# A change to a kernel

A Trainium2 kernel in raw Bass. Each change is traced through the code before it is run; then its result is given, and at the end why.

## The inputs

From the reference program:

~~~python
kernel_name = 'mk_gnn_preln_d4_gnn_r8_636a00'
~~~

The reference program's inputs, by name, type and shape:

~~~text
x: float32 [6250, 128]
src: int32 [106250]
dst: int32 [106250]
edge_attr3_4x1: float32 [106250, 4, 1]
edge_type_64: int32 [106250]
edge_weight1: float32 [106250, 1]
L0_gnn_W_self0: float32 [128, 128]
L0_gnn_W_neigh0: float32 [128, 128]
L0_gnn_b0: float32 [128]
L0_gnn_W_self1: float32 [128, 128]
L0_gnn_W_neigh1: float32 [128, 128]
L0_gnn_b1: float32 [128]
L0_gnn_W_self2: float32 [128, 128]
L0_gnn_W_neigh2: float32 [128, 128]
L0_gnn_b2: float32 [128]
L1_gnn_coeffs_t: float32 [3]
L1_gnn_lin_weight: float32 [3, 128, 128]
L1_gnn_lin_bias: float32 [3, 128]
L1_gnn_att_src: float32 [3, 1, 4, 32]
L1_gnn_att_dst: float32 [3, 1, 4, 32]
L3_gnn_weight: float32 [16, 128, 128]
L3_gnn_w_comp: float32 [64, 16]
L3_gnn_h_bias: float32 [128]
L3_gnn_loop_weight: float32 [128, 128]
~~~

## The kernel

This version passes the check below. Parts that the changes do not touch are left out, as marked.

~~~python
from contextlib import ExitStack
import concourse.bass as bass
from concourse import mybir
F32 = mybir.dt.float32
BF16 = mybir.dt.bfloat16
I32 = mybir.dt.int32
ALU = mybir.AluOpType
ACT = mybir.ActivationFunctionType
AX = mybir.AxisListType.X
P = 128
NODES = 6250
FEAT = 128
HEADS = 4
HC = FEAT // HEADS
EDGES = 106250
RELS = 64
BASES = 16
COEFS = 3
BLOCKS = -(-NODES // P)
LAST = NODES - (BLOCKS - 1) * P
ROWS = BLOCKS * P
EP = 125
EC = EDGES // EP
CT = 10
CHUNKS = EC // CT
CU = 5
CI = CHUNKS // CU
CB = CT * BLOCKS
SU = 10
SI = EC // SU
UNROLL = 16
HALF = UNROLL // 2
MAX_TILES = (EDGES + BLOCKS * (P - 1)) // P
TILES = -(-MAX_TILES // UNROLL) * UNROLL
ITERS = TILES // UNROLL
RING = 4
W = 8
AUX = FEAT + HEADS
GB = 7
# ... lines 40 to 44 left out
assert EP * EC == EDGES and CI * CU * CT == EC and SI * SU == EC and GB * GI == BLOCKS
assert TILES % 8 == 0 and TILES // 8 <= P and CB <= 512
PASSES = ["sage0 F", "sage1 F", "sage2 F", "peak F", "share F", "gat F",
          "rk0 F", "rk0 R", "rk1 F", "rk1 R", "rk2 F", "rk2 R", "rk3 F", "rk3 R", "rel F"]
GATHERED = [p for p in PASSES if p != "share F"]
# ... lines 50 to 55 stand in the diff
    with ExitStack() as ctx:
        def sb(name, shape, dt=F32):
            return ctx.enter_context(nc.sbuf_tensor(name, shape, dt))
        def sem(name):
# ... lines 60 to 66 left out
        list_dram = {"F": dram("list_f", (P * TILES, W)), "R": dram("list_r", (P * TILES, W))}
        block_dram = {"F": dram("block_f", (TILES,), I32), "R": dram("block_r", (TILES,), I32)}
        X = sb("X", [P, BLOCKS, FEAT])
        H = sb("H", [P, BLOCKS, FEAT])
        work = sb("work", [P, BLOCKS * (FEAT + AUX)])
        K = work[:, 0:BLOCKS * FEAT].rearrange("p (b f) -> p b f", f=FEAT)
        ACC = work[:, BLOCKS * FEAT:].rearrange("p (b f) -> p b f", f=AUX)
        lists = {"F": sb("list_F", [P, TILES, W]), "R": sb("list_R", [P, TILES, W])}
        other = {"F": sb("other_F", [P, TILES]), "R": sb("other_R", [P, TILES])}
        block_of = {"F": sb("block_F", [1, TILES], I32), "R": sb("block_R", [1, TILES], I32)}
        rows = sb("rows", [P, UNROLL, AUX])
# ... lines 78 to 87 stand in the diff
        ones = sb("ones", [P, P], BF16)
        zeros = sb("zeros", [P, 512], BF16)
        w_pair = sb("w_pair", [P, 6, FEAT])
        bias = sb("bias", [P, 5, FEAT])
        a_src = sb("a_src", [P, FEAT])
        a_dst = sb("a_dst", [P, FEAT])
# ... lines 94 to 99 left out
        PEAK = sb("PEAK", [P, BLOCKS, HEADS])
        ADM = sb("ADM", [P, BLOCKS, 2 * HEADS])
        REC = sb("REC", [P, BLOCKS, HEADS])
        peak_tile = sb("peak_tile", [P, HEADS])
        turned_a = sb("turned_a", [P, GB, P])
        turned_b = sb("turned_b", [P, GB, P])
# ... lines 106 to 117 stand in the diff
        bases_sb = work[0:BASES, RELS * FEAT:RELS * FEAT + 4096].rearrange("b (i o) -> b i o", o=32)
        def place(at, n, dt=F32, p=EP):
            v = work[0:p, at:at + n]
            return v if dt == F32 else v.bitcast(dt)
        src_i, dst_i, type_i = (place(EC * k, EC, I32) for k in range(3))
        norm_f = place(EC * 3, EC)
        attr_f = place(EC * 4, EC * HEADS)
        hi_f = {"F": place(EC * 8, EC), "R": place(EC * 9, EC)}
# ... lines 126 to 145 stand in the diff
        x_loaded = sem("x_loaded")
        iotas = sem("iotas")
        consts = sem("consts")
# ... lines 149 to 154 left out
        blocks_ready = sem("blocks_ready")
        blocks_written = sem("blocks_written")
        blocks_loaded = sem("blocks_loaded")
        records_ready = sem("records_ready")
        staged = sem("staged")
        scattered = [sem(f"scattered{s}") for s in range(SU)]
        list_loaded = sem("list_loaded")
        step = sem("step")
# ... lines 163 to 168 left out
        tile_members = sem("tile_members")
        tile_scaled = sem("tile_scaled")
        summed = sem("summed")
        added = sem("added")
        diag_ready = sem("diag_ready")
        turned = sem("turned")
        turned_copied = sem("turned_copied")
# ... lines 176 to 195 left out
        go = sem("go")
# ... lines 197 to 209 left out
        def _(sp):
            for view, arr in ((src_i, src), (dst_i, dst), (type_i, edge_type)):
                sp.dma_start(view, arr.rearrange("(p c) -> p c", p=EP)).then_inc(raw_loaded, 16)
            sp.dma_start(norm_f, edge_weight.rearrange("(p c) o -> p (c o)", p=EP)).then_inc(raw_loaded, 16)
            sp.dma_start(attr_f, edge_attr.rearrange("(p c) h o -> p (c h o)", p=EP)).then_inc(raw_loaded, 16)
            sp.wait_ge(pads_ready, 2)
            for key in "FR":
                sp.dma_start(list_dram[key].rearrange("(p t) w -> p (t w)", p=P),
                             lists[key][:, :, :].rearrange("p t w -> p (t w)")).then_inc(pads_written, 16)
            sp.dma_start(X[:, 0:BLOCKS - 1, :], x[0:(BLOCKS - 1) * P, :].rearrange("(b p) f -> p b f", p=P)).then_inc(x_loaded, 16)
            sp.dma_start(X[0:LAST, BLOCKS - 1, :], x[(BLOCKS - 1) * P:NODES, :]).then_inc(x_loaded, 16)
            for k, key in enumerate("FR"):
                sp.wait_ge(blocks_ready, k + 1)
# ... lines 223 to 231 stand in the diff
            for name in TABLES:
                sp.wait_ge(table_ready, n + 1)
                rows_of = ACC[:, :, 0:FEAT] if name in ("rk1", "rk2", "rk3") else H[:, :, :]
                sp.dma_start(table.rearrange("(b p) f -> p b f", p=P), rows_of).then_inc(table_written, 16)
                n += 1
                if name == "gat":
# ... lines 238 to 243 stand in the diff
                else:
                    sp.wait_ge(rel_copied, 4 * q)
                sp.dma_start(bases_sb, rel_weight[:, :, q * 32:(q + 1) * 32]).then_inc(bases_loaded, 16)
            rel_rows = rel_table.rearrange("(b p r) f -> p b (r f)", p=P, r=RELS)
            for q in range(4):
                if q < 3:
                    sp.wait_ge(rel_staged, q + 1)
                    sp.dma_start(rel_rows[:, 0, q * SQ:(q + 1) * SQ], stage[:, q, :]).then_inc(rel_written[q], 16)
            sp.wait_ge(rel_staged, 4)
            sp.dma_start(rel_rows[:, 0, 3 * SQ:], stage[:, 0, :]).then_inc(rel_written[0], 16)
            with sp.Fori(0, (BLOCKS - 1) // 3) as i:
                for n in range(12):
                    sp.wait_ge(rel_staged, i * 12 + (5 + n))
                    sp.dma_start(rel_rows[:, bass.ds(i * 3 + (1 + n // 4), 1), (n % 4) * SQ:(n % 4 + 1) * SQ],
                                 stage[:, (n + 1) % 3, :]).then_inc(rel_written[(n + 1) % 3], 16)
            sp.wait_ge(result_ready, 1)
            sp.dma_start(out[0:(BLOCKS - 1) * P, :].rearrange("(b p) f -> p b f", p=P), X[:, 0:BLOCKS - 1, :]).then_inc(written, 16)
            sp.dma_start(out[(BLOCKS - 1) * P:NODES, :], X[0:LAST, BLOCKS - 1, :]).then_inc(written, 16)
            sp.wait_ge(written, 32)
        @block.gpsimd
        def _(pool):
# ... lines 265 to 279 stand in the diff
                with pool.Fori(0, ITERS) as i:
                    for s in range(UNROLL):
                        if s % HALF == 0:
                            pool.wait_ge(index_ready, i * 2 + (n0 // HALF + s // HALF + 1))
                            pool.sem_inc(go, 1)
                        pool.wait_ge(summed, i * UNROLL + (m0 + s + 1))
# ... lines 286 to 291 stand in the diff
                    table_at(pool, stage_name)
                    gathers(name, table, FEAT)
                elif stage_name == "peak":
                    pool.wait_ge(table_written, 16 * 5)
                    gathers(name, peak_table, HEADS)
                else:
# ... lines 298 to 303 stand in the diff
            loads += [(w_loop[:, :], loop_weight), (w_comp_t[:, :], w_comp.rearrange("r b -> b r")),
                      (coef[:, :], coeffs.partition_broadcast(P)), (bias[:, 4, :], h_bias.partition_broadcast(P))]
            loads += [(bias[:, n, :], b.partition_broadcast(P)) for n, b in enumerate((b0, b1, b2))]
            loads += [(turned_a[:, 0:COEFS, :], lin_weight.rearrange("b o i -> o b i")),
                      (turned_a[:, 3:3 + COEFS, :], lin_bias.rearrange("b o -> (b o)").partition_broadcast(P)),
                      (turned_b[:, 0:COEFS, :], att_src.rearrange("b q h c -> (b q h c)").partition_broadcast(P)),
                      (turned_b[:, 3:3 + COEFS, :], att_dst.rearrange("b q h c -> (b q h c)").partition_broadcast(P))]
# ... lines 311 to 333 stand in the diff
                key = name[-1]
                with act.Fori(0, ITERS) as i:
                    for h in range(2):
                        act.wait_ge(summed, i * UNROLL + (n0 + (h + 1) * HALF))
                        act.sem_inc(go, 1)
                        nc.scalar.copy(index[:, h * HALF:(h + 1) * HALF],
                                       lists[key][:, bass.ds(i * UNROLL + h * HALF, HALF), word]).then_inc(index_ready, 1)
# ... lines 341 to 343 left out
            def peak_pass():
                n0, g0 = tiles_before(PASSES, "peak F"), tiles_before(GATHERED, "peak F")
                def refill(i_from, h):
                    act.wait_ge(summed, i_from * UNROLL + (n0 + UNROLL + (h + 1) * HALF))
                    act.sem_inc(go, 1)
                    nc.scalar.copy(index[:, h * HALF:(h + 1) * HALF],
                                   lists["F"][:, bass.ds(i_from * UNROLL + UNROLL + h * HALF, HALF), 0]).then_inc(index_ready, 1)
# ... lines 351 to 360 stand in the diff
                                   lists["F"][:, h * HALF:(h + 1) * HALF, 0]).then_inc(index_ready, 1)
                with act.Fori(0, ITERS - 1) as i:
                    for s in range(UNROLL):
# ... lines 364 to 366 left out
                    refill(i, 1)
                for s in range(UNROLL):
                    diagonals(ITERS - 1, s)
# ... lines 370 to 384 stand in the diff
                    act.wait_ge(peak_consts, 1)
                    peak_pass()
                elif name == "share F":
                    share_pass()
                else:
                    if name == "rk0 F":
# ... lines 391 to 396 stand in the diff
                self.dve, self.n, self.reg, self.per = dve, 0, None, 0
            def __call__(self, ins, wait=True):
                self.n += 1
                ins.then_inc(step, 1)
                if wait:
                    self.dve.wait_ge(step, self.n if self.reg is None else self.reg * self.per + self.n)
            def enter(self, reg, per):
                self.reg, self.per, self.n0 = reg, per, self.n
# ... lines 405 to 409 left out
        def _(dve):
            v = nc.vector
            def move(into, of):
                return v.tensor_scalar(into, of, 1.0, None, ALU.mult)
            st = Steps(dve)
            dve.sem_inc(chunk_ranked, 2)
            dve.sem_inc(added, RING)
# ... lines 417 to 422 stand in the diff
            v.tensor_scalar(earlier[:, :], iota[:, :], part[:, 0:1], None, ALU.is_gt).then_inc(consts, 1)
            v.memset(ones[:, :], 1.0).then_inc(consts, 1)
            v.memset(zeros[:, :], 0.0).then_inc(consts, 1)
            st(v.memset(rows[:, :, :], 1.0), False)
            st(v.memset(X[:, BLOCKS - 1, :], 0.0), False)
            for key in "FR":
                st(v.memset(lists[key][:, :, :], 0.0))
                v.memset(lists[key][:, :, 2], -1.0).then_inc(pads_ready, 1)
# ... lines 431 to 444 left out
            def members(key, i, t, m0):
                dve.wait_ge(chunk_summed, i * CU + (m0 + t + 1))
                hi = hi_f[key][:, bass.ds(i * CU * CT + t * CT, CT)].unsqueeze(2).to_broadcast([EP, CT, BLOCKS])
                v.tensor_tensor(member_bf[:, t, :].rearrange("p (c b) -> p c b", b=BLOCKS), hi,
                                iota[0:EP, 0:BLOCKS].unsqueeze(1).to_broadcast([EP, CT, BLOCKS]),
                                ALU.is_equal).then_inc(chunk_members, 1)
            for k, key in enumerate("FR"):
# ... lines 452 to 476 left out
                with dve.Fori(0, CI) as i:
# ... lines 478 to 480 left out
                    for t in range(CU):
                        dve.wait_ge(chunk_summed, i * CU + (m0 + t + 1 + CU))
# ... lines 483 to 486 left out
                        dve.sem_inc(go, 1)
                        st(v.tensor_reduce(pos_f[:, bass.ds(i * CU * CT + t * CT, CT)], rank3, AX, ALU.add), False)
                        v.tensor_tensor(carry, carry, ps[:, 3 + t % 3, 0:BLOCKS], ALU.add).then_inc(chunk_ranked, 1)
                        dve.wait_ge(chunk_ranked, i * CU + (k * CHUNKS + t + 1 + 2))
# ... lines 491 to 494 left out
                v.scalar_tensor_tensor(out=to_row[key], in0=key_t, scalar=float(TILES), in1=to_row[key],
                                       op0=ALU.mult, op1=ALU.add).then_inc(records_ready, 1)
                dve.wait_ge(records_ready, k + 1)
            dve.wait_ge(weights_loaded, 16 * 17)
            for into, of in ((bias[:, 3, :], turned_a[:, 3:6, :]), (a_src[:, :], turned_b[:, 0:3, :]),
                             (a_dst[:, :], turned_b[:, 3:6, :]), (mean[:, 0, :], turned_a[:, 0:3, :])):
                st(v.tensor_scalar(into, of[:, 0, :], coef[:, 0:1], None, ALU.mult))
                for n in range(1, COEFS):
                    ins = v.scalar_tensor_tensor(out=into, in0=of[:, n, :], scalar=coef[:, n:n + 1], in1=into, op0=ALU.mult, op1=ALU.add)
                    if n == COEFS - 1:
                        ins.then_inc(gat_mixed, 1)
                    else:
                        st(ins)
# ... lines 508 to 527 stand in the diff
                st(v.tensor_tensor(K, H[:, :, :], H[:, :, :], ALU.mult))
                st(v.tensor_reduce(stat[:, 1, :], K, AX, ALU.add))
                v.tensor_scalar(stat[:, 1, :], stat[:, 1, :], 1.0 / FEAT, LN_EPS, ALU.mult, ALU.add).then_inc(variance, 1)
                dve.wait_ge(root, k + 1)
                st(v.reciprocal(stat[:, 3, :], stat[:, 2, :]))
                st(v.tensor_tensor(H[:, :, :], H[:, :, :], wide(stat[:, 3, :]), ALU.mult))
            def relu_to_table():
                v.tensor_scalar(H[:, :, :], H[:, :, :], 0.0, None, ALU.max).then_inc(table_ready, 1)
            def block_sums(name, width=FEAT, weights=None, aux=None, scale_by_weight=False):
                key = name[-1]
                n0, g0, a0 = tiles_before(PASSES, name), tiles_before(GATHERED, name), tiles_before(ACCUMULATED, name)
                with dve.Fori(0, ITERS) as i:
                    st.enter(i, (1 if weights == "attr" else 0) + (UNROLL if aux else 0))
                    blk = blocks_of_body(mybir.EngineType.DVE, key, i)
# ... lines 542 to 544 left out
                    for s in range(UNROLL + 2):
                        if s < UNROLL:
                            dve.wait_ge(summed, i * UNROLL + (n0 + s + UNROLL - RING + 1))
                            node = lists[key][:, bass.ds(i * UNROLL + s, 1), 2]
                            if scale_by_weight:
                                v.tensor_scalar(onehot[:, s % RING, :], iota[:, :], node, lists[key][:, bass.ds(i * UNROLL + s, 1), 7],
                                                ALU.is_equal, ALU.mult).then_inc(tile_members, 1)
                            else:
                                v.tensor_scalar(onehot[:, s % RING, :], iota[:, :], node, None, ALU.is_equal).then_inc(tile_members, 1)
                            if weights:
# ... lines 555 to 559 left out
                                v.tensor_tensor(scaled[:, s % RING, 0:FEAT].rearrange("p (h c) -> p h c", c=HC),
                                                rows[:, s, 0:FEAT].rearrange("p (h c) -> p h c", c=HC),
                                                w.unsqueeze(2).to_broadcast([P, HEADS, HC]), ALU.mult).then_inc(tile_scaled, 1)
                        if s >= 2:
                            q = s - 2
                            dve.wait_ge(summed, i * UNROLL + (n0 + q + UNROLL + 1))
                            dve.wait_ge(added, i * UNROLL + (a0 + q + RING))
                            at = ACC[:, bass.ds(blk[q], 1), 0:width].rearrange("p b f -> p (b f)")
                            v.tensor_tensor(at, at, ps[:, q % RING, 0:width], ALU.add).then_inc(added, 1)
                    st.leave(ITERS)
                dve.wait_ge(added, a0 + TILES + RING)
            def dense(k):
                pair = k < 3
                with dve.Fori(0, GI) as i:
# ... lines 574 to 576 left out
                    if pair:
                        st(hold, False)
                        v.tensor_tensor(mean[:, :, :], ACC[:, bass.ds(i * GB, GB), 0:FEAT],
                                        rdeg[:, bass.ds(i * GB, GB)].unsqueeze(2).to_broadcast([P, GB, FEAT]), ALU.mult).then_inc(dense_in, 1)
# ... lines 581 to 583 left out
                    ins = v.tensor_copy(turned_a[:, :, :].rearrange("p g f -> p (g f)"), ps[:, 0:2, :].rearrange("p k f -> p (k f)")[:, 0:GB * P])
                    if pair:
                        st(ins, False)
                        ins = v.tensor_copy(turned_b[:, :, :].rearrange("p g f -> p (g f)"), ps[:, 2:4, :].rearrange("p k f -> p (k f)")[:, 0:GB * P])
                    ins.then_inc(dense_copied, 1)
                    dve.wait_ge(dense_out, i + c)
                    hv = H[:, bass.ds(i * GB, GB), :]
                    st(v.tensor_tensor(hv, ps[:, 4:6, :].rearrange("p k f -> p (k f)")[:, 0:GB * P].rearrange("p (g f) -> p g f", f=FEAT),
                                       bias[:, k, :].unsqueeze(1).to_broadcast([P, GB, FEAT]), ALU.add))
                    if k < 2:
# ... lines 594 to 601 stand in the diff
                if k == 0:
                    st(v.tensor_scalar(rdeg[:, :], ACC[:, :, FEAT], 1.0, None, ALU.max))
                    st(v.reciprocal(rdeg[:, :], rdeg[:, :]))
                dve.wait_ge(table_written, 16 * (k + 1))
# ... lines 606 to 612 left out
            for vec, into in ((a_src, PEAK[:, :, :]), (a_dst, ADM[:, :, 0:HEADS])):
                st(v.tensor_tensor(K, H[:, :, :], vec[:, :].unsqueeze(1).to_broadcast([P, BLOCKS, FEAT]), ALU.mult))
                st(v.tensor_reduce(into, K.rearrange("p b (h c) -> p b h c", c=HC), AX, ALU.add))
            v.memset(peak_tile[:, 0:1], 0.0).then_inc(table_ready, 1)
            v.memset(peak_tile[:, 1:2], 0.0).then_inc(table_ready, 1)
            dve.wait_ge(table_ready, 5)
            st(v.memset(ADM[:, :, HEADS:], -BIG))
# ... lines 620 to 637 stand in the diff
                        at = ADM[:, bass.ds(blk[q], 1), HEADS:].rearrange("p b h -> p (b h)")
                        v.tensor_tensor(at, at, peak_tile[:, :], ALU.max).then_inc(added, 1)
                st.leave(ITERS)
            dve.wait_ge(added, a0 + TILES + RING)
            dve.wait_ge(table_written, 16 * 5)
            st(v.tensor_tensor(PEAK[:, :, :], ADM[:, :, HEADS:], ADM[:, :, 0:HEADS], ALU.add))
            st(v.scalar_tensor_tensor(out=ADM[:, :, HEADS:], in0=PEAK[:, :, :], scalar=SLOPE, in1=PEAK[:, :, :], op0=ALU.mult, op1=ALU.max))
# ... lines 645 to 654 stand in the diff
                dve.wait_ge(shares_exp, i + 1)
                st(v.tensor_tensor(alpha16[:, 0, :, :], share[:, bass.ds(i * UNROLL, UNROLL), :], adm16[:, :, 0:HEADS], ALU.add))
                st(v.scalar_tensor_tensor(out=alpha16[:, 1, :, :], in0=alpha16[:, 0, :, :], scalar=SLOPE, in1=alpha16[:, 0, :, :], op0=ALU.mult, op1=ALU.max))
                v.tensor_tensor(alpha16[:, 1, :, :], alpha16[:, 1, :, :], adm16[:, :, HEADS:], ALU.subtract).then_inc(shares_raw, 1)
# ... lines 659 to 670 left out
            st(v.tensor_tensor(X[:, :, :], X[:, :, :], H[:, :, :], ALU.add))
            for k in range(4):
                if k:
# ... lines 674 to 679 stand in the diff
                    st(v.tensor_scalar(REC[:, :, :], ACC[:, :, FEAT:AUX], TINY, None, ALU.max))
                    st(v.reciprocal(REC[:, :, :], REC[:, :, :]))
                for h in range(HEADS):
                    part_of = ACC[:, :, h * HC:(h + 1) * HC]
                    st(v.tensor_tensor(part_of, part_of, REC[:, :, h].unsqueeze(2).to_broadcast([P, BLOCKS, HC]), ALU.mult), h == HEADS - 1)
                st(v.scalar_tensor_tensor(out=X[:, :, :], in0=A, scalar=(0.125, 0.375, 0.375, 0.125)[k], in1=X[:, :, :], op0=ALU.mult, op1=ALU.add))
                if k == 0:
                    st(v.tensor_copy(K, A))
                    v.scalar_tensor_tensor(out=A, in0=A, scalar=1.0 / 3.0, in1=H[:, :, :], op0=ALU.mult, op1=ALU.add).then_inc(table_ready, 1)
                elif k == 1:
                    st(v.scalar_tensor_tensor(out=A, in0=K, scalar=-1.0 / 3.0, in1=A, op0=ALU.mult, op1=ALU.add))
                    st(v.scalar_tensor_tensor(out=K, in0=K, scalar=2.0 / 3.0, in1=A, op0=ALU.mult, op1=ALU.subtract))
                    v.tensor_tensor(A, A, H[:, :, :], ALU.add).then_inc(table_ready, 1)
                elif k == 2:
                    st(v.tensor_tensor(A, A, K, ALU.add))
                    v.tensor_tensor(A, A, H[:, :, :], ALU.add).then_inc(table_ready, 1)
            norm_relu(3)
            v.tensor_scalar(H[:, :, :], H[:, :, :], 0.0, None, ALU.max).then_inc(bases_free, 1)
            dve.wait_ge(bases_free, 1)
            with dve.Fori(0, GI) as i:
                st.enter(i, 0)
                move(held[:, :, :], H[:, bass.ds(i * GB, GB), :]).then_inc(dense_in, 1)
                dve.wait_ge(dense_turned, i + (7 * 4 + 1))
                move(H[:, bass.ds(i * GB, GB), :], ps[:, 0:2, :].rearrange("p k f -> p (k f)")[:, 0:GB * P].rearrange("p (g f) -> p g f", f=P)).then_inc(dense_copied, 1)
                st.leave(GI)
            for g in range(FEAT // 8):
                dve.wait_ge(rel_mixed, g + 1)
                v.tensor_copy(W_REL.rearrange("p (r o) -> p o r", o=FEAT)[:, g * 8:(g + 1) * 8, :],
                              ps[:, 6 + g % 2, :].rearrange("p (o r) -> p o r", r=RELS)).then_inc(rel_copied, 1)
            v.tensor_copy(held[:, 0, :], H[:, 0, :]).then_inc(block_held, 1)
            for u in range(4):
# ... lines 711 to 713 left out
                v.tensor_copy(stage[:, u % 3, :], ps[:, 4 * (u % 2):4 * (u % 2) + 4, :].rearrange("p k f -> p (k f)")).then_inc(rel_staged, 1)
            with dve.Fori(0, (BLOCKS - 1) // 3) as i:
                move(held[:, 0:3, :], H[:, bass.ds(i * 3 + 1, 3), :]).then_inc(block_held, 1)
                for n in range(12):
                    dve.wait_ge(rel_product, i * 12 + (5 + n))
                    dve.wait_ge(rel_written[(n + 1) % 3], i * 64 + 16 * ((4 + n) // 3))
                    v.tensor_copy(stage[:, (n + 1) % 3, :], ps[:, 4 * (n % 2):4 * (n % 2) + 4, :].rearrange("p k f -> p (k f)")).then_inc(rel_staged, 1)
            st(v.memset(ACC, 0.0))
            block_sums("rel F", scale_by_weight=True)
            with dve.Fori(0, GI) as i:
                st.enter(i, 3)
                move(held[:, :, :], H[:, bass.ds(i * GB, GB), :]).then_inc(dense_in, 1)
# ... lines 726 to 731 left out
                st.leave(GI)
            v.memset(peak_tile[:, :], 0.0).then_inc(result_ready, 1)
        @block.tensor
        def _(pe):
# ... lines 736 to 741 stand in the diff
                with pe.Fori(0, CI) as i:
                    for t in range(CU):
                        pe.wait_ge(chunk_members, i * CU + (2 * k * CHUNKS + t + 1))
                        mm(ps[:, 6, 0:CB], ones[0:EP, :], member_bf[:, t, :], start=False, stop=False, skip_group_check=True).then_inc(chunk_summed, 1)
                mm(ps[:, 6, 0:CB], ones[0:EP, :], zeros[0:EP, 0:CB], start=False, stop=True).then_inc(counts_closed, 1)
                with pe.Fori(0, CI) as i:
                    for t in range(CU):
                        pe.wait_ge(chunk_members, i * CU + ((2 * k + 1) * CHUNKS + t + 1))
                        pe.wait_ge(chunk_ranked, i * CU + (k * CHUNKS + t + 1))
# ... lines 751 to 758 left out
                        for c in range(CT):
                            ins = mm(total, ones[0:EP, :], member_bf[:, t, c * BLOCKS:(c + 1) * BLOCKS], start=(c == 0), stop=(c == CT - 1))
                        ins.then_inc(chunk_summed, 1)
            pe.wait_ge(gat_mixed, 4)
            tr(ps[:, 7, 0:FEAT], mean[:, 0, :], ident[:, :]).then_inc(gat_turned, 1)
            def block_sums(name, width=FEAT, weighted=False):
                n0, g0, a0 = tiles_before(PASSES, name), tiles_before(GATHERED, name), tiles_before(ACCUMULATED, name)
                with pe.Fori(0, ITERS) as i:
                    for s in range(UNROLL):
                        pe.wait_ge(tile_members, i * UNROLL + (n0 + s + 1))
# ... lines 769 to 775 left out
                        mm(ps[:, s % RING, 0:width], onehot[:, s % RING, :], right, start=True, stop=True).then_inc(summed, 1)
            def turn(dst_bank, of, j):
                return tr(ps[:, dst_bank + j // 4, (j % 4) * P:(j % 4 + 1) * P], of, ident[:, :])
            def dense(k):
                pair = k < 3
                with pe.Fori(0, GI) as i:
                    pe.wait_ge(dense_in, i + (7 * k + 1))
                    for j in range(GB):
                        ins = turn(0, held[:, j, :], j)
                        if pair:
                            ins = turn(2, mean[:, j, :], j)
                    ins.then_inc(dense_turned, 1)
                    pe.wait_ge(dense_copied, i + (7 * k + 1))
                    for j in range(GB):
                        o = ps[:, 4 + j // 4, (j % 4) * P:(j % 4 + 1) * P]
                        ins = mm(o, turned_a[:, j, :], w_pair[:, 2 * k, :] if pair else w_gat[:, :], start=True, stop=not pair)
                        if pair:
                            ins = mm(o, turned_b[:, j, :], w_pair[:, 2 * k + 1, :], start=False, stop=True)
                    ins.then_inc(dense_out, 1)
# ... lines 795 to 799 left out
            n0, a0 = tiles_before(PASSES, "peak F"), tiles_before(ACCUMULATED, "peak F")
            with pe.Fori(0, ITERS) as i:
                for s in range(UNROLL):
                    o = ps[:, s % RING, :]
                    pe.wait_ge(tile_members, i * UNROLL + (n0 + s + 1))
# ... lines 805 to 825 stand in the diff
                    block_sums(f"rk{k} {key}", AUX if k == 0 else FEAT, True)
            with pe.Fori(0, GI) as i:
                pe.wait_ge(dense_in, i + (7 * 4 + 1))
                pe.wait_ge(dense_copied, i + 7 * 4)
                for j in range(GB):
                    ins = turn(0, held[:, j, :], j)
                ins.then_inc(dense_turned, 1)
            for g in range(FEAT // 8):
# ... lines 834 to 836 left out
                for o in range(8):
                    ins = mm(ps[:, 6 + g % 2, o * RELS:(o + 1) * RELS], bases_sb[:, :, (g % 4) * 8 + o], w_comp_t[:, :], start=True, stop=True)
                ins.then_inc(rel_mixed, 1)
            pe.wait_ge(dense_copied, 7 * 5)
            pe.wait_ge(rel_copied, FEAT // 8)
            def product(n):
                q = n % 4
                for c in range(4):
                    ins = mm(ps[:, 4 * (n % 2) + c, :], held[:, n // 4, :],
                             W_REL[:, (4 * q + c) * 512:(4 * q + c + 1) * 512], start=True, stop=True)
                ins.then_inc(rel_product, 1)
# ... lines 848 to 858 left out
            with pe.Fori(0, GI) as i:
                pe.wait_ge(dense_in, i + (7 * 5 + 1))
                for j in range(GB):
                    ins = mm(ps[:, 4 + j // 4, (j % 4) * P:(j % 4 + 1) * P], held[:, j, :],
# ... lines 863 to 883 left out
~~~

## The check

Each version is built for the chip and then run in the instruction-level simulator with its race detector on. The run must end, and the outputs must be finite and agree with the reference within bounds. A version can fail by a data race, a semaphore race, a deadlock, NaN or inf, wrong values, a read of memory that it has not written, or a refusal by the build. The simulator fills memory that was never written with NaN and refuses most reads of bytes that still belong to an earlier tile. The race detector takes semaphore waits and drains, with what follows from them, as order. Queue order serves between TensorE's matmuls and transposes, except in the row-tile case below; on another engine it does not order a compute instruction's write after an earlier compute instruction's read, whatever the distance. It also counts as data races, when nothing orders them, two engines on one PSUM bank and 32-partition quadrant, reads included; two matmuls from different row tiles of one tiling mode into one bank and quadrant; and two Pool instructions in which different Q7 cores both read or both write the same 16 partitions, the cores being counted from each operand's start partition. A wait on an engine's compute instruction covers its earlier compute instructions. Most reads of SBUF or PSUM bytes last written under another tensor's name are refused, padding included.

## Change 1, to the kernel above

~~~diff
--- before.py
+++ after.py
@@ -50,6 +50,7 @@
 ACCUMULATED = [p for p in PASSES if p not in ("share F",)]
 WEIGHTED = [p for p in PASSES if p[:3] in ("gat", "rk0", "rk1", "rk2", "rk3")]
 TABLES = ["sage0", "sage1", "sage2", "gat", "rk0", "rk1", "rk2", "rk3"]
+PAUSES = {"sage0 F": 12, "sage1 F": 12, "sage2 F": 24, "peak F": 29, "gat F": 8}
 def gnn_kernel(nc, x, src, dst, edge_attr, edge_type, edge_weight, W_self0, W_neigh0, b0, W_self1,
                W_neigh1, b1, W_self2, W_neigh2, b2, coeffs, lin_weight, lin_bias, att_src, att_dst,
                rel_weight, w_comp, h_bias, loop_weight, out):
@@ -78,10 +79,13 @@
         scaled = sb("scaled", [P, RING, AUX])
         onehot = sb("onehot", [P, RING, P])
         index = sb("index", [P, UNROLL], I32)
+        record = sb("record", [EP, SU, W])
+        target = sb("target", [EP, SU], I32)
         share16 = sb("share16", [P, UNROLL, HEADS])
         iota_i = sb("iota_i", [P, P], I32)
         part_i = sb("part_i", [P, 1], I32)
         iota = sb("iota", [P, P])
+        iota_bf = sb("iota_bf", [P, P], BF16)
         part = sb("part", [P, 1])
         ident = sb("ident", [P, P])
         earlier = sb("earlier", [P, P], BF16)
@@ -106,12 +110,15 @@
         mean = sb("mean", [P, GB, P])
         held = rows[:, :, :].rearrange("p s f -> p (s f)")[:, 0:GB * P].rearrange("p (g f) -> p g f", f=P)
         share = work[:, 0:TILES * HEADS].rearrange("p (t h) -> p t h", h=HEADS)
-        diag = work[:, BLOCKS * FEAT:BLOCKS * FEAT + 2 * HEADS * P].rearrange("p (s h e) -> p s h e", s=2, h=HEADS)
-        absent = work[:, BLOCKS * FEAT + 2 * HEADS * P:BLOCKS * FEAT + 2 * HEADS * P + RING * P // 2].bitcast(BF16).rearrange("p (s e) -> p s e", s=RING)
-        never = work[:, BLOCKS * FEAT + 2048:BLOCKS * FEAT + 2048 + P // 2].bitcast(BF16)
-        member = work[:, BLOCKS * FEAT + 2560:BLOCKS * FEAT + 2560 + RING * P].rearrange("p (s e) -> p s e", s=RING)
-        adm16 = work[:, BLOCKS * FEAT + 3200:BLOCKS * FEAT + 3200 + UNROLL * 2 * HEADS].rearrange("p (t h) -> p t h", h=2 * HEADS)
-        alpha16 = work[:, BLOCKS * FEAT + 3400:BLOCKS * FEAT + 3400 + 2 * UNROLL * HEADS].rearrange("p (s t h) -> p s t h", s=2, h=HEADS)
+        scratch = work[:, BLOCKS * FEAT:]
+        diag = scratch[:, 0:RING * HEADS * P].rearrange("p (s h e) -> p s h e", s=RING, h=HEADS)
+        absent = scratch[:, 2048:2048 + RING * P // 2].bitcast(BF16).rearrange("p (s e) -> p s e", s=RING)
+        never = scratch[:, 2304:2304 + P // 2].bitcast(BF16)
+        adm16 = scratch[:, 3200:3200 + UNROLL * 2 * HEADS].rearrange("p (t h) -> p t h", h=2 * HEADS)
+        alpha16 = scratch[:, 3400:3400 + 2 * UNROLL * HEADS].rearrange("p (s t h) -> p s t h", s=2, h=HEADS)
+        hflat = H[:, :, :].rearrange("p b f -> p (b f)")
+        onehot4 = hflat[:, 0:2 * RING * P].rearrange("p (s t e) -> p s t e", s=2, t=RING)
+        member4 = hflat[:, 2 * RING * P:4 * RING * P].rearrange("p (s t e) -> p s t e", s=2, t=RING)
         W_REL = work[:, 0:RELS * FEAT]
         SQ = 4 * 512
         stage = lists["R"][:, :, :].rearrange("p t w -> p (t w)")[:, 0:3 * SQ].rearrange("p (s n) -> p s n", s=3)
@@ -126,20 +133,17 @@
         key_t = place(EC * 10, EC, I32)
         pos_f = place(EC * 11, EC)
         self_f = place(EC * 12, EC)
-        hflat = H[:, :, :].rearrange("p b f -> p (b f)")
-        to_row = {"F": hflat[0:EP, 0:EC].bitcast(I32), "R": hflat[0:EP, EC:2 * EC].bitcast(I32)}
-        member_bf = hflat[0:EP, 2 * EC:2 * EC + CU * CB // 2].bitcast(BF16).rearrange("p (s n) -> p s n", s=CU)
-        rank_t = hflat[0:EP, 3600:3600 + CB]
-        carry = hflat[:, 4100:4100 + BLOCKS]
-        small = hflat[:, 4150:4150 + 8 * BLOCKS].rearrange("p (k b) -> p k b", k=8)
-        small_i = hflat[:, 4550:4550 + BLOCKS].bitcast(I32)
-        tile_no_i = hflat[:, 4600:4608].bitcast(I32)
-        tile_no = hflat[:, 4608:4616]
-        tile_blk = hflat[:, 4616:4624]
-        tile_blk_i = hflat[:, 4624:4632].bitcast(I32)
-        tile_cmp = hflat[:, 4640:4640 + 8 * BLOCKS].rearrange("p (t b) -> p t b", b=BLOCKS)
-        record = hflat[0:EP, 5100:5100 + SU * W].rearrange("p (t w) -> p t w", w=W)
-        row16 = hflat[0:EP, 5200:5200 + SU].bitcast(I32)
+        to_row = {"F": place(0, EC, I32), "R": other["R"][0:EP, 0:EC].bitcast(I32)}
+        member_bf = work[0:EP, 900:900 + CU * CB // 2].bitcast(BF16).rearrange("p (s n) -> p s n", s=CU)
+        rank_t = work[0:EP, 2200:2200 + CB]
+        carry = work[:, 2700:2700 + BLOCKS]
+        small = work[:, 2750:2750 + 5 * BLOCKS].rearrange("p (k b) -> p k b", k=5)
+        small_i = work[:, 3150:3150 + BLOCKS].bitcast(I32)
+        tile_no_i = work[:, 11060:11068].bitcast(I32)
+        tile_no = work[:, 11068:11076]
+        tile_blk = work[:, 11076:11084]
+        tile_blk_i = work[:, 11084:11092].bitcast(I32)
+        tile_cmp = work[:, 11100:11100 + 8 * BLOCKS].rearrange("p (t b) -> p t b", b=BLOCKS)
         ps = ctx.enter_context(nc.psum_tensor("ps", [P, 8, 512], F32))
         raw_loaded = sem("raw_loaded")
         weights_loaded = sem("weights_loaded")
@@ -223,9 +227,9 @@
                 sp.dma_start(block_dram[key].rearrange("(p j) -> p j", j=8), tile_blk_i[0:TILES // 8, :]).then_inc(blocks_written, 16)
                 sp.wait_ge(blocks_written, 16 * (k + 1))
                 sp.dma_start(block_of[key][:, :], block_dram[key].rearrange("(o t) -> o t", o=1)).then_inc(blocks_loaded, 16)
-            for k, key in enumerate("FR"):
-                for s in range(SU):
-                    sp.wait_ge(scattered[s], 16 * SI * (k + 1))
+            def load_list(k, key):
+                for q in range(SU):
+                    sp.wait_ge(scattered[q], 16 * SI * (k + 1))
                 sp.dma_start(lists[key][:, :, :].rearrange("p t w -> p (t w)"),
                              list_dram[key].rearrange("(p t) w -> p (t w)", p=P)).then_inc(list_loaded, 16)
             n = 0
@@ -238,6 +242,10 @@
                     sp.wait_ge(table_ready, n + 1)
                     sp.dma_start(peak_table.rearrange("(b p) h -> p b h", p=P), PEAK[:, :, :]).then_inc(table_written, 16)
                     n += 1
+                if name == "sage0":
+                    load_list(0, "F")
+                if name == "rk0":
+                    load_list(1, "R")
             for q in range(4):
                 if q == 0:
                     sp.wait_ge(bases_free, 1)
@@ -265,15 +273,28 @@
             nc.gpsimd.iota(iota_i[:, :], pattern=[[1, P]], base=0, channel_multiplier=0).then_inc(iotas, 1)
             nc.gpsimd.iota(part_i[:, :], pattern=[[0, 1]], base=0, channel_multiplier=1).then_inc(iotas, 1)
             nc.gpsimd.iota(tile_no_i, pattern=[[1, 8]], base=0, channel_multiplier=8).then_inc(iotas, 1)
+            def scatters(k, key, i, first=False):
+                half = SU // 2
+                for h in range(2):
+                    a = h * half
+                    if not first:
+                        for q in range(a, a + half):
+                            pool.wait_ge(scattered[q], i * 16 + 16 * SI * k)
+                            pool.sem_inc(go, 1)
+                    c = slice(a, a + half) if first else bass.ds(i * SU + a, half)
+                    nc.gpsimd.tensor_copy(target[:, a:a + half], to_row[key][:, c]).then_inc(staged, 1)
+                    nc.gpsimd.tensor_copy(record[:, a:a + half, :], lists[key][0:EP, c, :]).then_inc(staged, 1)
+                    pool.wait_ge(staged, 2 * h + 2 if first else i * 4 + (4 * SI * k + 2 * h + 2))
+                    if not first:
+                        pool.sem_inc(go, 1)
+                    for q in range(a, a + half):
+                        pool.indirect_dma_start(out=list_dram[key], out_offset=bass.IndirectOffsetOnAxis(ap=target[:, q:q + 1], axis=0),
+                                                in_=record[:, q, :], in_offset=None).then_inc(scattered[q], 16)
             pool.wait_ge(pads_written, 32)
-            for k, key in enumerate("FR"):
-                with pool.Fori(0, SI) as i:
-                    for s in range(SU):
-                        if s % (SU // 2) == 0:
-                            pool.wait_ge(staged, i * 4 + (4 * SI * k + 2 + 2 * (s // (SU // 2))))
-                            pool.sem_inc(go, 1)
-                        pool.indirect_dma_start(out=list_dram[key], out_offset=bass.IndirectOffsetOnAxis(ap=row16[:, s:s + 1], axis=0),
-                                                in_=record[:, s, :], in_offset=None).then_inc(scattered[s], 16)
+            pool.wait_ge(records_ready, 1)
+            scatters(0, "F", 0, first=True)
+            with pool.Fori(1, SI) as i:
+                scatters(0, "F", i)
             def gathers(name, from_table, columns):
                 n0 = tiles_before(GATHERED, name)
                 m0 = tiles_before(PASSES, name)
@@ -286,6 +307,7 @@
                         pool.sem_inc(go, 1)
                         pool.indirect_dma_start(out=rows[:, s, 0:columns], out_offset=None, in_=from_table,
                                                 in_offset=bass.IndirectOffsetOnAxis(ap=index[:, s:s + 1], axis=0)).then_inc(landed[s], 16)
+            done = 0
             for name in GATHERED:
                 stage_name = name.split()[0]
                 if stage_name in TABLES:
@@ -298,6 +320,12 @@
                     for s in range(3):
                         pool.wait_ge(rel_written[s], 16 * len([n for n in range(4 * BLOCKS) if n % 3 == s]))
                     gathers(name, rel_table, FEAT)
+                if name in PAUSES:
+                    pool.wait_ge(records_ready, 2)
+                    with pool.Fori(done, done + PAUSES[name]) as i:
+                        scatters(1, "R", i)
+                    done += PAUSES[name]
+            assert done == SI
         @block.scalar
         def _(act):
             loads = [(w_pair[:, n, :], w) for n, w in enumerate((W_self0, W_neigh0, W_self1, W_neigh1, W_self2, W_neigh2))]
@@ -311,23 +339,6 @@
             for view, arr in loads:
                 act.dma_start(view, arr).then_inc(weights_loaded, 16)
             act.sem_inc(shares_exp, 1)
-            for k, key in enumerate("FR"):
-                act.wait_ge(records_ready, k + 1)
-                for s in range(SU):
-                    if k:
-                        act.wait_ge(scattered[s], 16 * SI)
-                for h in range(2):
-                    a, b = h * SU // 2, (h + 1) * SU // 2
-                    nc.scalar.copy(row16[:, a:b], to_row[key][:, a:b]).then_inc(staged, 1)
-                    nc.scalar.copy(record[:, a:b, :], lists[key][0:EP, a:b, :]).then_inc(staged, 1)
-                with act.Fori(1, SI) as i:
-                    for h in range(2):
-                        a, n = h * SU // 2, SU // 2
-                        for s in range(a, a + n):
-                            act.wait_ge(scattered[s], i * 16 + 16 * SI * k)
-                            act.sem_inc(go, 1)
-                        nc.scalar.copy(row16[:, a:a + n], to_row[key][:, bass.ds(i * SU + a, n)]).then_inc(staged, 1)
-                        nc.scalar.copy(record[:, a:a + n, :], lists[key][0:EP, bass.ds(i * SU + a, n), :]).then_inc(staged, 1)
             def indices(name):
                 n0 = tiles_before(PASSES, name)
                 word = 1 if name == "rel F" else 0
@@ -351,10 +362,10 @@
                 def diagonals(i, s):
                     act.wait_ge(landed[s], i * 16 + (g0 + 16))
                     act.sem_inc(go, 1)
-                    act.wait_ge(summed, i * UNROLL + (n0 + s + UNROLL - 1))
+                    act.wait_ge(summed, i * UNROLL + (n0 + s + UNROLL - RING + 1))
                     act.sem_inc(go, 1)
-                    for h in range(HEADS):
-                        nc.scalar.mul(diag[:, s % 2, h, :], ident[:, :], rows[:, s, h:h + 1]).then_inc(diag_ready, 1)
+                    for h in range(HEADS - 1):
+                        nc.scalar.mul(diag[:, s % RING, h, :], ident[:, :], rows[:, s, h:h + 1]).then_inc(diag_ready, 1)
                 for h in range(2):
                     act.wait_ge(summed, n0 + (h + 1) * HALF)
                     nc.scalar.copy(index[:, h * HALF:(h + 1) * HALF],
@@ -370,15 +381,15 @@
             def share_pass():
                 n0 = tiles_before(PASSES, "share F")
                 with act.Fori(0, ITERS) as i:
-                    for s in range(UNROLL):
-                        act.wait_ge(turned, i * UNROLL + (s + 1))
-                        nc.scalar.copy(member[:, s % RING, :], ps[:, 4 + s % 2, 0:P]).then_inc(turned_copied, 1)
+                    for g in range(UNROLL // RING):
+                        act.wait_ge(turned, i * (UNROLL // RING) + (g + 3))
+                        nc.scalar.copy(member4[:, g % 2, :, :].rearrange("p t e -> p (t e)"), ps[:, 4 + g % 2, :]).then_inc(turned_copied, 1)
                     act.wait_ge(shares_raw, i + 1)
                     act.sem_inc(go, 1)
                     at = share[:, bass.ds(i * UNROLL, UNROLL), :]
                     nc.scalar.activation(at, alpha16[:, 1, :, :], ACT.Exp).then_inc(shares_exp, 1)
-            act.wait_ge(list_loaded, 32)
             root_of(0)
+            act.wait_ge(list_loaded, 16)
             for name in PASSES:
                 if name == "peak F":
                     root_of(1)
@@ -391,6 +402,8 @@
                         root_of(2)
                     if name == "rel F":
                         root_of(3)
+                    if name == "rk0 R":
+                        act.wait_ge(list_loaded, 32)
                     indices(name)
         class Steps:
             def __init__(self, dve):
@@ -417,6 +430,7 @@
             dve.sem_inc(fetch_read, 1)
             dve.wait_ge(iotas, 3)
             st(v.tensor_copy(iota[:, :], iota_i[:, :]), False)
+            st(v.tensor_copy(iota_bf[:, :], iota_i[:, :]), False)
             st(v.tensor_copy(part[:, :], part_i[:, :]), False)
             st(v.tensor_copy(tile_no, tile_no_i))
             v.tensor_scalar(ident[:, :], iota[:, :], part[:, 0:1], None, ALU.is_equal).then_inc(consts, 1)
@@ -508,20 +522,19 @@
             dve.wait_ge(gat_mixed, 4)
             dve.wait_ge(gat_turned, 1)
             st(v.tensor_copy(w_gat[:, :], ps[:, 7, 0:FEAT]))
-            dve.wait_ge(list_loaded, 32)
-            for key in "FR":
+            def list_back(k, key):
+                dve.wait_ge(list_loaded, 16 * (k + 1))
                 node = lists[key][:, :, 2]
                 st(v.tensor_scalar(other[key][:, :], node, float(P), None, ALU.is_lt))
                 st(v.scalar_tensor_tensor(out=node, in0=other[key][:, :], scalar=float(P), in1=node, op0=ALU.mult, op1=ALU.add))
                 st(v.tensor_scalar(node, node, float(-P), None, ALU.add))
-            dve.wait_ge(blocks_loaded, 32)
             def wide(a):
                 return a.unsqueeze(2).to_broadcast([P, BLOCKS, FEAT])
             def heads(a):
                 return a.rearrange("p b (h c) -> p (b h) c", c=HC)
             def over_heads(a):
                 return a.rearrange("p b h -> p (b h)").unsqueeze(2).to_broadcast([P, BLOCKS * HEADS, HC])
-            def norm_relu(k):
+            def norm_relu(k, K=K):
                 st(v.tensor_reduce(stat[:, 0, :], X[:, :, :], AX, ALU.add))
                 st(v.tensor_scalar(stat[:, 0, :], stat[:, 0, :], -1.0 / FEAT, None, ALU.mult))
                 st(v.tensor_tensor(H[:, :, :], X[:, :, :], wide(stat[:, 0, :]), ALU.add))
@@ -594,8 +607,11 @@
                         st(v.tensor_scalar(hv, hv, 0.0, None, ALU.max))
                     st.leave(GI)
             dve.wait_ge(x_loaded, 32)
-            norm_relu(0)
+            dve.wait_ge(blocks_written, 32)
+            norm_relu(0, ACC[:, :, 0:FEAT])
             relu_to_table()
+            list_back(0, "F")
+            dve.wait_ge(blocks_loaded, 32)
             for k in range(3):
                 st(v.memset(ACC, 0.0))
                 block_sums(f"sage{k} F", width=AUX if k == 0 else FEAT)
@@ -620,18 +636,19 @@
             v.tensor_scalar(never, ident[:, :], -BIG, None, ALU.mult).then_inc(peak_consts, 1)
             n0, g0, a0 = tiles_before(PASSES, "peak F"), tiles_before(GATHERED, "peak F"), tiles_before(ACCUMULATED, "peak F")
             with dve.Fori(0, ITERS) as i:
-                st.enter(i, 3 * UNROLL)
+                st.enter(i, 4 * UNROLL)
                 blk = blocks_of_body(mybir.EngineType.DVE, "F", i)
-                for s in range(UNROLL + 2):
+                for s in range(UNROLL + 3):
                     if s < UNROLL:
                         dve.wait_ge(summed, i * UNROLL + (n0 + s + UNROLL - RING + 1))
                         node = lists["F"][:, bass.ds(i * UNROLL + s, 1), 2]
                         dve.wait_ge(landed[s], i * 16 + (g0 // UNROLL * 16 + 16))
                         st(move(share[:, bass.ds(i * UNROLL + s, 1), :].rearrange("p t h -> p (t h)"), rows[:, s, 0:HEADS]), False)
                         st(v.tensor_scalar(onehot[:, s % RING, :], iota[:, :], node, None, ALU.is_equal), False)
-                        v.tensor_scalar(absent[:, s % RING, :], iota[:, :], node, None, ALU.not_equal).then_inc(tile_members, 1)
-                    if s >= 2:
-                        q = s - 2
+                        st(v.tensor_scalar(diag[:, s % RING, HEADS - 1, :], ident[:, :], rows[:, s, HEADS - 1:HEADS], None, ALU.mult), False)
+                        v.tensor_scalar(absent[:, s % RING, :], iota_bf[:, :], node, None, ALU.not_equal).then_inc(tile_members, 1)
+                    if s >= 3:
+                        q = s - 3
                         dve.wait_ge(summed, i * UNROLL + (n0 + q + UNROLL + 1))
                         dve.wait_ge(added, i * UNROLL + (a0 + q + RING))
                         st(v.tensor_reduce(peak_tile[:, :], ps[:, q % RING, :].rearrange("p (h e) -> p h e", h=HEADS), AX, ALU.max))
@@ -645,10 +662,11 @@
             n0 = tiles_before(PASSES, "share F")
             with dve.Fori(0, ITERS) as i:
                 st.enter(i, 2)
-                for s in range(UNROLL):
-                    dve.wait_ge(summed, i * UNROLL + (n0 + s + UNROLL - RING + 1))
-                    v.tensor_scalar(onehot[:, s % RING, :], iota[:, :], lists["F"][:, bass.ds(i * UNROLL + s, 1), 2], None,
-                                    ALU.is_equal).then_inc(tile_members, 1)
+                for g in range(UNROLL // RING):
+                    dve.wait_ge(turned, i * (UNROLL // RING) + (g + 1))
+                    v.tensor_tensor(onehot4[:, g % 2, :, :], iota[:, :].unsqueeze(1).to_broadcast([P, RING, P]),
+                                    lists["F"][:, bass.ds(i * UNROLL + g * RING, RING), 2].unsqueeze(2).to_broadcast([P, RING, P]),
+                                    ALU.is_equal).then_inc(tile_members, RING)
                 dve.wait_ge(summed, i * UNROLL + (n0 + 2 * UNROLL))
                 v.tensor_copy(adm16.rearrange("p t h -> p (t h)"), ps[:, 6, 0:UNROLL * 2 * HEADS]).then_inc(fetch_read, 1)
                 dve.wait_ge(fetch_read, i + 2)
@@ -674,6 +692,8 @@
                     dve.wait_ge(table_written, 16 * (6 + k))
                 st(v.memset(ACC, 0.0))
                 for key in "FR":
+                    if k == 0 and key == "R":
+                        list_back(1, "R")
                     block_sums(f"rk{k} {key}", width=AUX if k == 0 else FEAT, weights="attr", aux="attr" if k == 0 else None)
                 A = ACC[:, :, 0:FEAT]
                 if k == 0:
@@ -736,6 +756,7 @@
             mm, tr = nc.tensor.matmul, nc.tensor.transpose
             pe.sem_inc(chunk_summed, CU)
             pe.sem_inc(summed, UNROLL)
+            pe.sem_inc(turned, 2)
             pe.wait_ge(consts, 4)
             for k in range(2):
                 mm(ps[:, 6, 0:CB], ones[0:EP, :], zeros[0:EP, 0:CB], start=True, stop=False)
@@ -805,21 +826,25 @@
                     pe.wait_ge(added, i * UNROLL + (a0 + s + 1))
                     mm(o.rearrange("p (h e) -> p h e", h=HEADS), absent[:, s % RING, :],
                        never.unsqueeze(1).to_broadcast([P, HEADS, P]), start=True, stop=False)
-                    pe.wait_ge(diag_ready, i * UNROLL * HEADS + HEADS * (s + 1))
-                    mm(o, onehot[:, s % RING, :], diag[:, s % 2, :, :].rearrange("p h e -> p (h e)"), start=False, stop=True).then_inc(summed, 1)
+                    pe.wait_ge(diag_ready, i * UNROLL * (HEADS - 1) + (HEADS - 1) * (s + 1))
+                    mm(o, onehot[:, s % RING, :], diag[:, s % RING, :, :].rearrange("p h e -> p (h e)"), start=False, stop=True).then_inc(summed, 1)
             n0 = tiles_before(PASSES, "share F")
             with pe.Fori(0, ITERS) as i:
                 blk = blocks_of_body(mybir.EngineType.PE, "F", i)
                 pe.wait_ge(fetch_read, i + 1)
-                for s in range(UNROLL + 1):
-                    if s < UNROLL:
-                        pe.wait_ge(tile_members, i * UNROLL + (n0 + s + 1))
-                        tr(ps[:, 4 + s % 2, 0:P], onehot[:, s % RING, :], ident[:, :]).then_inc(turned, 1)
-                    if s >= 1:
-                        q = s - 1
-                        pe.wait_ge(turned_copied, i * UNROLL + (q + 1))
-                        mm(ps[:, 6, q * 2 * HEADS:(q + 1) * 2 * HEADS], member[:, q % RING, :],
-                           ADM[:, bass.ds(blk[q], 1), :].rearrange("p b h -> p (b h)"), start=True, stop=True).then_inc(summed, 1)
+                for g in range(UNROLL // RING + 1):
+                    if g < UNROLL // RING:
+                        pe.wait_ge(tile_members, i * UNROLL + (n0 + (g + 1) * RING))
+                        for t in range(RING):
+                            ins = tr(ps[:, 4 + g % 2, t * P:(t + 1) * P], onehot4[:, g % 2, t, :], ident[:, :])
+                        ins.then_inc(turned, 1)
+                    if g >= 1:
+                        pe.wait_ge(turned_copied, i * (UNROLL // RING) + g)
+                        for t in range(RING):
+                            q = (g - 1) * RING + t
+                            ins = mm(ps[:, 6, q * 2 * HEADS:(q + 1) * 2 * HEADS], member4[:, (g - 1) % 2, t, :],
+                                     ADM[:, bass.ds(blk[q], 1), :].rearrange("p b h -> p (b h)"), start=True, stop=True)
+                        ins.then_inc(summed, RING)
             block_sums("gat F", AUX, True)
             for k in range(4):
                 for key in "FR":
~~~

### Trace

1. Hunks in order.
   - PAUSES: iteration counts for five passes.
   - New tensors `record`, `target`, `iota_bf`.
   - `scratch` carve-up: `diag` grows to four slots; `onehot4`/`member4` lie in H.
   - Sorting temporaries move from H to `work`; `to_row["R"]` moves to `other["R"]`.
   - SP: `load_list` after the sage0 and rk0 table writes.
   - Pool: `scatters` now copies as well as scatters; the R part is split among the gather passes.
   - ACT: staging removed, three diagonals per tile, grouped copies in share, list waits moved.
   - DVE: `iota_bf`, `list_back`, `norm_relu(0, ACC...)`, peak lag 3, grouped one-hots.
   - PE: `turned` pre-increment, diagonal counts, grouped transposes.

2. Sizes. BLOCKS = 49, TILES = 880, ITERS = 55, EC = 850, SI = 85. The PAUSES sum is 12+12+24+29+8 = 85, so `assert done == SI` holds. New SBUF is 320+40+256 = 616 bytes. The printed tensors sum to about 208,100 before the change. The hidden ones (`w_gat`, `w_loop`, `w_comp_t`, `coef`, `rdeg`, `stat`) are estimated at 2.3 KB, giving near 211,000 against the about 208 KiB the Trainium skill's SBUF page leaves after descriptor scratch. It fits on that estimate, though narrowly.

3. Pool staging, F. First trip: copies raise `staged` to 2, then 4; the waits are 2 and 4. For i=1, h=0, `scattered[q] >= 16` frees `target` and `record`, then the wait is 4+2 = 6. The last trip, i=84, waits for 338 and 340. R begins with `scattered[q] >= 1360` and staged 342. All operands start at partition 0, so each Q7 core keeps its own partitions, and the wait on `staged` precedes the descriptor read. Closed.

4. Does anything overwrite scatter sources? `to_row["F"]` is work 0..850. `member_bf` is 900..2125, `rank_t` 2200..2690, `carry` 2700..2749, `small` 2750..2995, `small_i` 3150..3199. R ranking therefore misses 0..850. `norm_relu(0, ACC[:, :, 0:FEAT])` starts at 6272, also clear. It covers `tile_blk_i` (11084), which a DMA reads; `dve.wait_ge(blocks_written, 32)` orders that. The next write to K follows sage gathers, which need `list_loaded`, hence all F scatters. `lists["R"]` and `other["R"]` are rewritten only after `scattered[q] >= 2720` and `list_loaded >= 32`.

5. Are raw inputs destroyed early? `member_bf` covers `dst_i` and `type_i`, `rank_t` reaches into `norm_f`, and `to_row["F"]` covers `src_i`. Their readers are in left-out lines. No printed line reads them after the overwrite; `members` reads `hi_f` at 6800, which stays separate.

6. `to_row["R"]` is `other["R"][0:EP, 0:EC]`, F32 with no bitcast, while F is I32. Is it consumed correctly? The printed producer is an arithmetic mult/add with `in1=to_row[key]`; as floats the row numbers, below 112,640, are exact. `nc.gpsimd.tensor_copy(target..., to_row...)` converts F32 to I32. The instruction that first fills `to_row` is left out; a raw-bit shift into it would go wrong, since the skill's DVE scalar-operand page says raw-bit mode passes bits unconverted. This stays an open risk, unproved by the printed lines.

7. List order. SP writes the sage0 table, waits for all F scatters, then loads F. DVE raises `table_ready` before `list_back(0)`. ACT runs `root_of(0)` before waiting for 16, and DVE's `variance` also comes before its list wait. No cycle. R: all its scatters follow the "gat F" gathers at latest; SP loads R after the rk0 table; ACT and DVE wait for 32 just before "rk0 R". The second load cannot satisfy the first wait early, because it needs rk0.

8. Peak pass. DVE and ACT wait for `summed` at s+13 with 16 pre-counted, so tile s-4 has finished before slot s%4 is rewritten. For s=4 that is tile 0. DVE writes head 3 of `diag`, ACT heads 0..2; PE waits for `tile_members`, whose instruction follows the DVE diagonal, and for `diag_ready` 3(s+1), 48 per iteration. With lag 3, the add of tile 0 comes at s=3, and PE's tile 4 needs added ≥ 5, four of which are pre-counted. No cycle. Banks q and q+1..q+3 are distinct modulo 4. Counted steps per tile are move, onehot, diag and reduce: 64 per iteration, matching `4 * UNROLL`. The gather refill waits for `summed`, which covers both readers of `rows`.

9. `absent` compares `iota_bf` with an F32 pointer scalar; 0..127 is exact in bf16. `iota_bf` is written well before, covered by the awaited `tile_no` step.

10. Share pass, DVE side. `onehot4` lies at H 0..1024, `member4` at 1024..2048. The gat and peak table DMAs have finished by `table_written >= 80`. DVE waits for `turned` g+1 with 2 pre-counted: group 2 waits for 3, so group 0's transposes have read slot 0.

11. Share pass, PE and ACT. ACT waits for g+3, hence its own group. PE issues tr(g), then mm(g-1). Before tr(2) it has waited for `turned_copied` 1, so bank 4 is free. Group 2's `turned` follows mm(0) on PE, whose matmuls complete in program order per the skill's TensorE page, so `member4` slot 0 is free. At the end g=4 waits 4(i+1). ACT reads bank 4 or 5 while PE writes the other one or bank 6.

12. Counts there: `tile_members` +4 and `summed` +4, four groups, 16 each per iteration, matching later offsets. Four transposes of 128 F32 columns fill exactly one bank. Does later code need the damaged part of H? `X += H` follows gat; the line refreshing H is left out, but the H seen by share was already saved as the gat table.

13. Weighing. Every printed slot, bank and count closes. The riskiest new access is the share pass's reuse of H, closed by `dve.wait_ge(table_written, 16 * 5)` and the `turned` wait. The F32 `to_row["R"]` is the main residue; if its hidden producer works on bits, wrong values would follow. The forecast is a pass, with moderate confidence.

Verdict before the run: it passes the check (chance of passing: 60 in 100).

### Result

The version passed the check.

## Why change 1 passed

A near version failed with a data race:

~~~text
RaceCondition: Single-core race (core 0)
WRITE(work) without proper synchronization with prior op READ(work) that updates blocks_written to 32, but this WRITE only waited on blocks_written >= 16. The prior op is SDMA packets on HWDGE queue of SP (qSPDynamicHW) engines 0,1,2,3,4,5,6,7,8,9,10 (#11 on engine 0).
Prior Instruction I-67 :  SP DMACopy wait:S[blocks_ready]>=2 out=[dt.int32@block_r_set:[[8, 110], [1, 8]]] in=[dt.int32@work_set+11084:[[12740, 110], [1, 8]]] queue=qSPDynamicHW mode=Copy oob_is_err=True cce_op=AluOpType.bypass single_packet=False ant_dge_precooked=True  update:S[blocks_written]+=16
[cut]
~~~

From that version to this one:

~~~diff
--- before.py
+++ after.py
@@ -608,4 +608,5 @@
                     st.leave(GI)
             dve.wait_ge(x_loaded, 32)
+            dve.wait_ge(blocks_written, 32)
             norm_relu(0, ACC[:, :, 0:FEAT])
             relu_to_table()
~~~

The tightest place is `tile_blk_i`. The change moves it from H to `work[:, 11084:11092]` and gives `norm_relu` scratch at `ACC[:, :, 0:FEAT]`, starting at element 6272. The offset 11084 − 6272 = 4812 is row 36, column 60 of the 132-wide ACC, so the squares written by `v.tensor_tensor(K, H[:, :, :], H[:, :, :], ALU.mult)` land on it.

SP's second `blocks_written` DMA still reads those bytes. In the earlier kernel, with the buffer in H, `dve.wait_ge(blocks_loaded, 32)` preceded `norm_relu(0)`, and SP issues the loads behind its own `blocks_written` waits. The change moves that wait after the norm, so `dve.wait_ge(blocks_written, 32)` has to do the work.

The near version lacks only that line. Its message names the SP DMA reading `work_set+11084` into `block_r_set`, which brings `blocks_written` to 32, against a write of `work` that had waited only for 16. The writing instruction is cut off; it is likely the squares. The rule comes from the message: here the write must be ordered after the full 32. The Trainium skill agrees that only the full completion count shows a DMA has finished. The simulator pass says nothing of a chip run, which is not run.

The trace in hindsight. The forecast was right. Step 4 decided it: it found that the norm's scratch covers `tile_blk_i` and named `dve.wait_ge(blocks_written, 32)`, exactly the line whose absence races. Step 13 ranked the share pass's reuse of H above it, though the near run shows the sharper hazard was this one. Step 6 is false: the diff's line reads `"R": other["R"][0:EP, 0:EC].bitcast(I32)`, so `to_row` is I32 for both keys, `nc.gpsimd.tensor_copy(target[:, a:a + half], to_row[key][:, c])` copies I32 to I32, and the F32 residue that step 13 carries into its weighing does not exist. Step 2 rested on estimated sizes for hidden tensors; steps 5 and 12 rested on left-out readers and a left-out refresh of H. The pass settles these for this simulated run: the build found space, the early reuse of raw inputs raised no race, and the values were right.

To carry over. When a buffer that a DMA reads moves under another scratch view and an old wait moves later, compute the overlap and check that the first new writer waits for that DMA's full completion count, or for something issued behind such a wait.
